# A change to a kernel

A Trainium2 kernel in raw Bass. Each change is traced through the code before it is run; then its result is given, and at the end why.

## The inputs

The reference program's inputs, by name, type and shape:

~~~text
x: float32 [4, 512, 256]
cond_256: float32 [4, 64]
L0_cond_Wqkv: float32 [768, 256]
L0_cond_bqkv: float32 [768]
L0_cond_Wout: float32 [256, 256]
L0_cond_bout: float32 [256]
L0_cond_Wc1: float32 [256, 320]
L0_cond_bc1: float32 [256]
L0_cond_Wc2: float32 [16, 256]
L0_cond_bc2: float32 [16]
L0_cond_We1: float32 [256, 64]
L0_cond_be1: float32 [256]
L0_cond_We2: float32 [256, 256]
L0_cond_be2: float32 [256]
L0_cond_ln_g: float32 [256]
L0_cond_ln_b: float32 [256]
L1_cond_q_right: float32 [4, 64]
L1_cond_spectral_gate: float32 [1, 1, 1, 64]
~~~

## The kernel

This version passes the check below. Parts that the changes do not touch are left out, as marked.

~~~python
from contextlib import ExitStack
import concourse.bass as bass
from concourse import mybir
ALU = mybir.AluOpType
ACT = mybir.ActivationFunctionType
AX_X = mybir.AxisListType.X
F32 = mybir.dt.float32
F32R = mybir.dt.float32r
P = 128
B, S, E = 4, 512, 256
H, HD, CD = 16, 16, 64
KT = E // P
IT = S // P
HG = 4
G = H // HG
GF = HG * HD
VW = 32
FI = 0.3 * 0.7
COH_EPS = 1e-8
LN_EPS = 1e-5
SCALE = float(HD) ** -0.5
STEPS = G * IT * HG
GS = IT * HG
LEAD = 24
RING = 8
CUT = 14
TERMS = 4
ZERO_ROW = TERMS * HD
MAX_ROW = ZERO_ROW + 1
ROWS = MAX_ROW + 1
FRONT_OWN = [(1, "coh0"), (2, "coh1"), (5, "v3"), (8, "z"), (9, "max1")]
FRONT_TAIL = [(6, "tokens3"), (10, "back1"), (11, "out0"), (13, "out1")]
REST_OWN = [(16, "field"), (23, "tokens0"), (25, "max2"), (39, "tokens1"), (41, "max3"), (43, "back0"),
            (55, "tokens2")]
REST_NEXT = [(20, "q0"), (21, "k0"), (27, "v0"), (42, "v1"), (45, "q1"), (47, "k1"), (57, "max0"), (59, "v2")]
SETUP = ["cond", "q0", "k0", "field_pre", "q1", "k1", "v0", "v1", "v2", "field_pair", "field_logits",
         "max0"]
SETUP_MAX_STEP = 18
class Pass:
    def __init__(self, jobs, before, turn):
        self.order = [(name, b) for _, name, b in jobs]
        self.names = [name for name, _ in self.order]
        self.before, self.turn = before, turn
    def bank(self, job):
        return (self.before + self.names.index(job)) % 2
    def uses(self, job):
        return (self.before + self.names.index(job)) // 2 + PER_PASS // 2 * self.turn
    def ahead(self, job):
        n = self.names.index(job)
        return self.order[n - 2] if n >= 2 else None
def jobs_of(b, own_front, tail, own_rest, following):
    jobs = []
    if own_rest:
        jobs += [(t, name, b) for t, name in REST_OWN]
    if following:
        jobs += [(t, name, b + 1) for t, name in REST_NEXT]
    if tail:
        jobs += [(STEPS + t, name, b) for t, name in FRONT_TAIL]
    if own_front:
        jobs += [(STEPS + t, name, b + 1) for t, name in FRONT_OWN]
    return sorted(jobs, key=lambda job: job[0])
FIRST = Pass([(0, name, 0) for name in SETUP] + [(1, name, 0) for _, name in FRONT_OWN], 0, 0)
PER_PASS = len(FRONT_OWN + FRONT_TAIL + REST_OWN + REST_NEXT)
assert PER_PASS % 2 == 0
def loop_pass(r):
    return Pass(jobs_of(r, True, True, True, True), len(FIRST.order), r)
LAST = Pass(jobs_of(B - 1, False, True, True, False), len(FIRST.order), B - 1)
ROW_BV, ROW_BOUT, ROW_Q, ROW_GATE, ROW_BC2, ROW_BE2, ROW_LNG, ROW_LNB, ROW_END = (
# ... lines 69 to 71 left out
LEFT = [[(1, 0), (-1, 1), (-1, 2), (-1, 3)], [(1, 1), (1, 0), (-1, 3), (1, 2)],
        [(1, 2), (1, 3), (1, 0), (-1, 1)], [(1, 3), (-1, 2), (1, 1), (1, 0)]]
RIGHT = [[(1, 0), (1, 1), (1, 2), (1, 3)], [(-1, 1), (1, 0), (-1, 3), (1, 2)],
         [(-1, 2), (1, 3), (1, 0), (-1, 1)], [(-1, 3), (-1, 2), (1, 1), (1, 0)]]
def wait(eng, sem, value):
    if not (isinstance(value, int) and value <= 0):
        eng.wait_ge(sem, value)
def build(nc, x, xT, wqkvT, wc1T, wc2T, we2T, woutT, w64, rows, cols, pe_table, identity, fill, out):
    with ExitStack() as ctx:
        def sb(name, shape, dt=F32):
            return ctx.enter_context(nc.sbuf_tensor(name, shape, dt))
        def sem(name):
            return ctx.enter_context(nc.semaphore(name))
        w_raw = sb("w_raw", [P, KT, 1024])
        w_hi = sb("w_hi", [P, KT, 1024], F32R)
        w_lo = sb("w_lo", [P, KT, 1024], F32R)
        we2 = sb("we2", [P, KT, E])
        wo = sb("wo", [P, KT, E])
        wf = sb("wf", [P, KT, E])
        wc2 = sb("wc2", [P, KT, H])
        c64 = sb("c64", [CD, W64_END])
        row = sb("row", [P, ROW_END])
        col = sb("col", [P, COL_END])
        pe_tab = sb("pe_tab", [P, S])
        ident = sb("ident", [P, P])
        x_tok = sb("x_tok", [P, IT, E])
        x_raw = sb("x_raw", [P, KT, S])
        x_hi = sb("x_hi", [P, KT, S], F32R)
        x_lo = sb("x_lo", [P, KT, S], F32R)
        qk_hi = sb("qk_hi", [P, 2, S], F32R)
        qk_lo = sb("qk_lo", [P, 2, S], F32R)
        stack = sb("stack", [ROWS, 2, H, S], F32R)
        vals = sb("vals", [P, IT, H, VW])
        hT = sb("hT", [P, KT, S])
        zz = sb("zz", [P, IT * H])
        ez = sb("ez", [P, IT * H])
        coh = sb("coh", [P, IT, H])
        maxima = sb("maxima", [P, 2, GS])
        max_rows = sb("max_rows", [GS, P], F32R)
        probs = sb("probs", [P, RING, S])
        o_raw = sb("o_raw", [P, 2, S])
        den = sb("den", [P, IT, HG])
        rden = sb("rden", [P, IT, HG])
        o_tok = sb("o_tok", [P, IT, E])
        oT = sb("oT", [P, KT, S])
        y = sb("y", [P, IT, E])
        out_sb = sb("out_sb", [P, IT, E])
        q_all = sb("q_all", [P, 2, 2, 4, CD])
        q_s2 = sb("q_s2", [P, 2, 2, CD])
# ... lines 121 to 129 left out
        now = sb("now", [P, KT])
        fld = sb("fld", [B, 3, E])
        fstat = sb("fstat", [B, 8])
        fexp = sb("fexp", [B, S])
        fpair = sb("fpair", [B, P])
        fpairT = sb("fpairT", [P, B])
        fvec = sb("fvec", [P, KT])
        fa_now = pe_tab
        field_row = sb("field_row", [1, E])
        def bank(name):
            return ctx.enter_context(nc.psum_tensor(name, [P, S], F32))
        smax_ps = [bank(f"smax_ps{i}") for i in range(2)]
        st_ps = [bank(f"st_ps{i}") for i in range(2)]
        o_ps = [bank(f"o_ps{i}") for i in range(2)]
        job_ps = [bank(f"job_ps{i}") for i in range(2)]
        scratch = nc.dram_tensor("qk_scratch", (2, 4, P, S), F32, kind="Internal").ap()
        fa_rows = nc.dram_tensor("fa_rows", (B, S), F32, kind="Internal").ap()
        fill_copy = nc.dram_tensor("fill_copy", (2, S), F32, kind="Internal").ap()
        ld_wqk, ld_col, ld_wv, ld_w64, ld_row = map(sem, ("ld_wqk", "ld_col", "ld_wv", "ld_w64", "ld_row"))
        ld_we2, ld_wc2, ld_ident, ld_pe, ld_wo, ld_fill = map(
            sem, ("ld_we2", "ld_wc2", "ld_ident", "ld_pe", "ld_wo", "ld_fill"))
        ld_x, ld_tok = sem("ld_x"), sem("ld_tok")
        w_split, x_hi_done, x_lo_done = sem("w_split"), sem("x_hi_done"), sem("x_lo_done")
        job_filled = [sem(f"job_filled{i}") for i in range(2)]
        q_hi_done, q_lo_done, qk_written = sem("q_hi_done"), sem("q_lo_done"), sem("qk_written")
        stack_loaded = [sem(f"stack_loaded{g}") for g in range(G)]
        smax_filled, smax_reduced = sem("smax_filled"), sem("smax_reduced")
        max_rows_done, max_loaded = sem("max_rows_done"), sem("max_loaded")
        st_filled, exp_done, av_done, o_raw_done = sem("st_filled"), sem("exp_done"), sem("av_done"), sem("o_raw_done")
        v_ready, v_blank = sem("v_ready"), sem("v_blank")
        h_ready, z_done, ez_done, coh_done = sem("h_ready"), sem("z_done"), sem("ez_done"), sem("coh_done")
        norm_step, fvec_done, oT_ready = sem("norm_step"), sem("fvec_done"), sem("oT_ready")
        y_done, out_ready, out_stored = sem("y_done"), sem("out_ready"), sem("out_stored")
        now_done, pool_step, field_step = sem("now_done"), sem("pool_step"), sem("field_step")
        hE_done, fstat_done, frstd_done, fpair_done = sem("hE_done"), sem("fstat_done"), sem("frstd_done"), sem("fpair_done")
        fpairT_done, fmax_done, fexp_done, fatt_done = map(
            sem, ("fpairT_done", "fmax_done", "fexp_done", "fatt_done"))
        fa_written, fa_loaded = sem("fa_written"), sem("fa_loaded")
        field_row_filled, field_row_done = sem("field_row_filled"), sem("field_row_done")
        wf_done, rows_filled = sem("wf_done"), sem("rows_filled")
        def read_out(job, b):
            n = int(job[-1]) if job[-1].isdigit() else 0
            return {
                "q": (q_lo_done, 4 * b + 2 * n + 1), "k": (q_lo_done, 4 * b + 2 * n + 2),
                "v": (v_ready, G * b + n + 1), "max": (max_rows_done, G * b + n + 1),
                "coh": (h_ready, KT * b + n + 1), "z": (z_done, b + 1), "field": (fvec_done, b + 1),
                "tokens": (norm_step, 3 * (G * b + n) + 3), "back": (oT_ready, KT * b + n + 1),
                "out": (out_ready, 2 * b + n + 1), "cond": (hE_done, 4), "field_pre": (field_step, 1),
                "field_pair": (fpairT_done, 1), "field_logits": (fexp_done, 1),
            }[job.rstrip("0123")]
        def job_bank(p, job):
            return job_ps[p.bank(job)], job_filled[p.bank(job)]
        block = ctx.enter_context(nc.Block())
        @block.sync
        def _(sp):
            qk_w = wqkvT.rearrange("(k p) n -> p k n", p=P)
            sp.dma_start(w_raw[:, :, 0:2 * E], qk_w[:, :, 0:2 * E]).then_inc(ld_wqk, 16)
            sp.dma_start(row[:, :], rows.to_broadcast([P, ROW_END])).then_inc(ld_row, 16)
            sp.dma_start(w_raw[:, :, 2 * E:3 * E], qk_w[:, :, 2 * E:3 * E]).then_inc(ld_wv, 16)
            sp.dma_start(w_raw[:, :, 3 * E:4 * E],
                         wc1T[0:E, :].rearrange("(k p) n -> p k n", p=P)).then_inc(ld_wv, 16)
            def load_x(b):
                wait(sp, x_lo_done, b)
                sp.dma_start(x_raw[:, :, :], xT.rearrange("(k p) (b s) -> b p k s", p=P, b=B)[
                    bass.ds(b, 1)].rearrange("o p k s -> (o p) k s") if not isinstance(b, int) else
                    xT.rearrange("(k p) (b s) -> b p k s", p=P, b=B)[b]).then_inc(ld_x, 16)
            def load_tokens(b):
                wait(sp, y_done, b)
                src = x.rearrange("b (i p) e -> b p i e", p=P)
                src = src[b] if isinstance(b, int) else src[bass.ds(b, 1)].rearrange("o p i e -> (o p) i e")
                sp.dma_start(x_tok[:, :, :], src).then_inc(ld_tok, 16)
            def write_qk(b, half):
                wait(sp, q_lo_done, 4 * b + 2 * half + 2)
                dst = scratch[half].rearrange("n p s -> p n s")
                sp.dma_start(dst[:, 0:2, :], qk_hi[:, :, :].bitcast(F32)).then_inc(qk_written, 16)
                sp.dma_start(dst[:, 2, :], qk_lo[:, 1, :].bitcast(F32)).then_inc(qk_written, 16)
                sp.dma_start(dst[:, 3, :], qk_lo[:, 0, :].bitcast(F32)).then_inc(qk_written, 16)
            def read_stack(b, g):
                half, first = g // 2, (g % 2) * HG * HD
                wait(sp, st_filled, STEPS * (b - 1) + GS * (g + 1) if not isinstance(b, int) or b else 0)
                if g % 2 == 0:
                    wait(sp, qk_written, 48 * (2 * b + half + 1))
                src = scratch[half][:, first:first + GF, :].rearrange("n (h r) s -> r n h s", r=HD)
                dst = stack[:, :, g * HG:(g + 1) * HG, :].bitcast(F32)
                q_terms, k_terms = (0, 0, 3, 3), (1, 2, 1, 2)
                for t in range(TERMS):
                    for side, term in ((0, q_terms[t]), (1, k_terms[t])):
                        sp.dma_start(dst[t * HD:(t + 1) * HD, side], src[:, term]).then_inc(stack_loaded[g], 16)
            def store(b):
                for half in range(2):
                    wait(sp, out_ready, 2 * b + half + 1)
                    dst = out.rearrange("b (i p) e -> b p i e", p=P)
                    dst = dst[b] if isinstance(b, int) else dst[bass.ds(b, 1)].rearrange("o p i e -> (o p) i e")
                    sp.dma_start(dst[:, 2 * half:2 * half + 2, :],
                                 out_sb[:, 2 * half:2 * half + 2, :]).then_inc(out_stored, 16)
            def load_field(b):
                wait(sp, oT_ready, KT * b)
                if isinstance(b, int):
                    sp.wait_ge(fa_written, 16)
                    src = fa_rows[b:b + 1]
                else:
                    src = fa_rows[bass.ds(b, 1)]
                sp.dma_start(fa_now[:, :], src.to_broadcast([P, S])).then_inc(fa_loaded, 16)
            write_qk(0, 0)
            read_stack(0, 0)
# ... lines 235 to 250 left out
                read_stack(r + 1, 3)
                store(r)
                sp.wait_ge(out_stored, 32 * (r + 1))
                load_field(r + 1)
            store(B - 1)
            sp.wait_ge(out_stored, 16 * 2 * B)
        @block.gpsimd
        def _(pool):
            count = [0]
            def chain(ins):
                ins.then_inc(pool_step, 1)
                count[0] += 1
                pool.wait_ge(pool_step, count[0])
            def x_low(b):
                wait(pool, x_hi_done, b + 1)
                nc.gpsimd.tensor_tensor(x_lo[:, :, :], x_raw[:, :, :], x_hi[:, :, :].bitcast(F32),
                                        ALU.subtract).then_inc(x_lo_done, 1)
            x_low(0)
            nc.gpsimd.memset(fstat[:, 7:8], -0.5).then_inc(pool_step, 1)
            chain(nc.gpsimd.memset(q_half[:, :, :], -0.5))
            count[0] += 1
            pool.wait_ge(pool_step, 2)
            pool.wait_ge(fstat_done, 1)
            nc.gpsimd.tensor_tensor(fstat[:, 4:5], fstat[:, 3:4], fstat[:, 7:8], ALU.pow).then_inc(frstd_done, 1)
            pool.wait_ge(ld_row, 16)
            q_in = row[:, ROW_Q:ROW_Q + 2 * E].rearrange("p (n c d) -> p n c d", n=2, c=4)
            chain(nc.gpsimd.tensor_tensor(q_sq[:, :, :, :], q_in, q_in, ALU.mult))
            chain(nc.gpsimd.tensor_tensor(q_s2[:, :, :, :], q_sq[:, :, 0:2, :], q_sq[:, :, 2:4, :], ALU.add))
            chain(nc.gpsimd.tensor_tensor(q_ss[:, :, :], q_s2[:, :, 0, :], q_s2[:, :, 1, :], ALU.add))
            chain(nc.gpsimd.tensor_scalar(q_ss[:, :, :], q_ss[:, :, :], 1e-8, None, ALU.add))
            chain(nc.gpsimd.tensor_tensor(q_ss[:, :, :], q_ss[:, :, :], q_half[:, :, :], ALU.pow))
            chain(nc.gpsimd.tensor_tensor(q_ss[:, 1, :], q_ss[:, 1, :], row[:, ROW_GATE:ROW_GATE + CD], ALU.mult))
            for n in range(2):
                chain(nc.gpsimd.tensor_tensor(q_all[:, 0, n, :, :], q_in[:, n],
                                              q_ss[:, n, :].unsqueeze(1).to_broadcast([P, 4, CD]), ALU.mult))
            chain(nc.gpsimd.tensor_scalar(q_all[:, 1, :, :, :], q_all[:, 0, :, :, :], -1.0, None, ALU.mult))
            pool.wait_ge(w_split, 4)
            for c in range(4):
                for k in range(4):
                    s, n = LEFT[c][k]
                    nc.gpsimd.tensor_copy(left[:, k, c, :], q_all[:, (1 - s) // 2, 0, n, :]).then_inc(pool_step, 1)
                    s, n = RIGHT[k][c]
                    nc.gpsimd.tensor_copy(right[:, k, c, :], q_all[:, (1 - s) // 2, 1, n, :]).then_inc(pool_step, 1)
                    count[0] += 2
            pool.wait_ge(pool_step, count[0])
            for k in range(4):
                dst = amap if k == 0 else prod
                chain(nc.gpsimd.tensor_tensor(
                    dst[:, :, :, :], left[:, k].unsqueeze(2).to_broadcast([P, 4, 4, CD]),
                    right[:, k].unsqueeze(1).to_broadcast([P, 4, 4, CD]), ALU.mult))
                if k:
                    chain(nc.gpsimd.tensor_tensor(amap[:, :, :, :], amap[:, :, :, :], prod[:, :, :, :], ALU.add))
            diagonal = amap[:, :, :, :].rearrange("p c k d -> p (c k) d")[:, 0:16:5, :]
            chain(nc.gpsimd.tensor_scalar(diagonal, diagonal, 1.0, None, ALU.add))
            def apply_map(dst, tmp, src, n):
                d4 = dst.rearrange("p i (c d) -> p i c d", c=4)
                t4 = tmp.rearrange("p i (c d) -> p i c d", c=4)
                s4 = src.rearrange("p i (c d) -> p i c d", c=4)
                for k in range(4):
                    yield (d4 if k == 0 else t4, amap[:, :, k].unsqueeze(1).to_broadcast([P, n, 4, CD]),
                           s4[:, :, k].unsqueeze(2).to_broadcast([P, n, 4, CD]))
            tmp = prod[:, :, :, :].rearrange("p a b d -> p a (b d)")
            pool.wait_ge(ld_wo, 16)
            for k, (dst, a, s) in enumerate(apply_map(wf[:, :, :], tmp[:, 0:KT], wo[:, :, :], KT)):
                chain(nc.gpsimd.tensor_tensor(dst, a, s, ALU.mult))
                if k in (1, 2):
                    chain(nc.gpsimd.tensor_tensor(wf[:, :, :], wf[:, :, :], tmp[:, 0:KT], ALU.add))
            nc.gpsimd.tensor_tensor(wf[:, :, :], wf[:, :, :], tmp[:, 0:KT], ALU.add).then_inc(wf_done, 1)
            pool.wait_ge(wf_done, 1)
            base = count[0]
            def y_map(b):
                n = [base + 7 * b]
                def link(ins):
                    ins.then_inc(pool_step, 1)
                    n[0] = n[0] + 1
                    pool.wait_ge(pool_step, n[0])
                wait(pool, y_done, b)
                wait(pool, ld_tok, 16 * (b + 1))
                link(nc.gpsimd.tensor_tensor(x_tok[:, :, :], x_tok[:, :, :],
                                             row[:, ROW_BOUT:ROW_BOUT + E].unsqueeze(1).to_broadcast([P, IT, E]),
                                             ALU.add))
                wait(pool, out_ready, 2 * b)
                for k, (dst, a, s) in enumerate(apply_map(y[:, :, :], tmp, x_tok[:, :, :], IT)):
                    link(nc.gpsimd.tensor_tensor(dst, a, s, ALU.mult))
                    if k in (1, 2):
                        link(nc.gpsimd.tensor_tensor(y[:, :, :], y[:, :, :], tmp, ALU.add))
                nc.gpsimd.tensor_tensor(y[:, :, :], y[:, :, :], tmp, ALU.add).then_inc(y_done, 1)
            y_map(0)
            with pool.Fori(0, B - 1) as r:
                x_low(r + 1)
                y_map(r + 1)
        @block.scalar
        def _(act):
            act.dma_start(x_raw[:, :, :], xT.rearrange("(k p) (b s) -> b p k s", p=P, b=B)[0]).then_inc(ld_x, 16)
            act.dma_start(col[:, :], cols).then_inc(ld_col, 16)
            act.dma_start(c64[:, :], w64).then_inc(ld_w64, 16)
            act.dma_start(we2[:, :, :], we2T.rearrange("(k p) n -> p k n", p=P)).then_inc(ld_we2, 16)
            act.dma_start(fill_copy, fill).then_inc(ld_fill, 16)
            act.dma_start(ident[:, :], identity).then_inc(ld_ident, 16)
            act.dma_start(pe_tab[:, :], pe_table).then_inc(ld_pe, 16)
            act.dma_start(wc2[:, :, :], wc2T.rearrange("(k p) n -> p k n", p=P)).then_inc(ld_wc2, 16)
            act.dma_start(wo[:, :, :], woutT.rearrange("(k p) n -> p k n", p=P)).then_inc(ld_wo, 16)
            act.wait_ge(ld_fill, 16)
            act.dma_start(stack[ZERO_ROW:ZERO_ROW + 1].bitcast(F32).rearrange("o a h s -> o (a h) s"),
                          fill_copy[0:1, :].unsqueeze(1).to_broadcast([1, 2 * H, S])).then_inc(rows_filled, 16)
            act.dma_start(stack[MAX_ROW:ROWS, 1].bitcast(F32),
                          fill_copy[1:2, :].unsqueeze(1).to_broadcast([1, H, S])).then_inc(rows_filled, 16)
            def filled(p, job):
                ps, done = job_bank(p, job)
                wait(act, done, p.uses(job) + 1)
                return ps
            def x_high(b):
                wait(act, ld_x, 16 * (b + 1))
                wait(act, v_ready, 4 * b)
                nc.scalar.activation(x_hi[:, :, :], x_raw[:, :, :], ACT.Copy).then_inc(x_hi_done, 1)
            def qk_high(p, b, side, half):
                job = "qk"[side] + str(half)
                ps = filled(p, job)
                wait(act, qk_written, 48 * (2 * b + half))
                m = 2 * side + half
                nc.scalar.activation(qk_hi[:, side, :], ps[:, :], ACT.Identity,
                                     bias=col[:, COL_BQK + m:COL_BQK + m + 1]).then_inc(q_hi_done, 1)
            def max_row(p, b, g):
                ps = filled(p, f"max{g}")
                wait(act, max_loaded, 16 * (G * b + g))
                nc.scalar.activation(max_rows[:, :], ps[0:GS, 0:P], ACT.Copy, scale=-1.0).then_inc(max_rows_done, 1)
                wait(act, max_rows_done, G * b + g + 1)
                wait(act, stack_loaded[g], 128 * (b + 1))
                act.dma_start(stack[MAX_ROW:ROWS, 0, g * HG:(g + 1) * HG, :].bitcast(F32)
                              .rearrange("o h (i p) -> o (h i) p", p=P),
                              max_rows[:, :].bitcast(F32)).then_inc(max_loaded, 16)
            def coherence_hidden(p, b, blk):
                ps = filled(p, f"coh{blk}")
                wait(act, now_done, b + 1)
                nc.scalar.activation(hT[:, blk, :], ps[:, :], ACT.Tanh, bias=now[:, blk:blk + 1]).then_inc(h_ready, 1)
            def coherence_exp(b):
                wait(act, z_done, b + 1)
                nc.scalar.activation(ez[:, :], zz[:, :], ACT.Exp, scale=-1.0).then_inc(ez_done, 1)
            def attention_out(b, g):
                wait(act, av_done, IT * (G * b + g + 1))
                nc.scalar.activation(o_raw[:, g % 2, :], o_ps[g % 2][:, :], ACT.Copy).then_inc(o_raw_done, 1)
            def exponentials(b, t):
                wait(act, st_filled, STEPS * b + t + 1)
                if t % HG == 0:
                    wait(act, av_done, (STEPS * b + t) // HG - 1 if isinstance(b, int)
                         else (STEPS // HG) * b + t // HG - 1)
                nc.scalar.activation(probs[:, t % RING, :], st_ps[t % 2][:, :], ACT.Exp,
                                     scale=SCALE).then_inc(exp_done, 1)
# ... lines 399 to 416 left out
                            x_high(b + 1)
                        if t in (21, 22):
                            qk_high(p, b + 1, t - 21, 0)
                        if t in (46, 48):
                            qk_high(p, b + 1, (t - 46) // 2, 1)
                        if t == 58:
                            max_row(p, b + 1, 0)
                    if t in (20, 36, 52):
                        attention_out(b, t // GS - 1)
                    if t in (26, 42):
                        max_row(p, b, (t + 6) // GS)
                    exponentials(b, t)
            x_high(0)
            act.wait_ge(ld_col, 16)
            for half in range(2):
                for side in range(2):
                    qk_high(FIRST, 0, side, half)
            ps = filled(FIRST, "field_logits")
            act.wait_ge(fmax_done, 1)
            nc.scalar.activation(fexp[:, :], ps[0:B, :], ACT.Exp, bias=fstat[:, 5:6],
                                 accum_out=fstat[:, 6:7]).then_inc(fexp_done, 1)
            max_row(FIRST, 0, 0)
            front(FIRST, 0, True, False)
            with act.Fori(0, B - 1) as r:
                p = loop_pass(r)
                rest(p, r, True)
                front(p, r + 1, True, True)
            rest(LAST, B - 1, False)
            front(LAST, B, False, True)
        @block.vector
        def _(dve):
            def filled(p, job):
                ps, done = job_bank(p, job)
                wait(dve, done, p.uses(job) + 1)
                return ps
            def qk_low(p, b, side, half):
                ps = filled(p, "qk"[side] + str(half))
                m = 2 * side + half
                wait(dve, q_hi_done, 4 * b + 2 * half + side + 1)
                nc.vector.scalar_tensor_tensor(out=qk_lo[:, side, :], in0=ps[:, :],
                                               scalar=col[:, COL_BQK + m:COL_BQK + m + 1],
                                               in1=qk_hi[:, side, :].bitcast(F32),
                                               op0=ALU.add, op1=ALU.subtract).then_inc(q_lo_done, 1)
            def values(p, b, g):
                ps = filled(p, f"v{g}")
                wait(dve, av_done, IT * (G * (b - 1) + g + 1) if not isinstance(b, int) or b else 0)
                nc.vector.tensor_tensor(
                    vals[:, :, g * HG:(g + 1) * HG, 0:HD],
                    ps[:, 0:IT * GF].rearrange("p (i h d) -> p i h d", i=IT, h=HG),
                    row[:, ROW_BV + g * GF:ROW_BV + (g + 1) * GF].rearrange("p (h d) -> p h d", h=HG)
                    .unsqueeze(1).to_broadcast([P, IT, HG, HD]), ALU.add).then_inc(v_ready, 1)
            def coherence_sum(p, b):
                ps = filled(p, "z")
                nc.vector.tensor_tensor(
                    zz[:, :].rearrange("p (i h) -> p i h", i=IT),
                    ps[:, 0:IT * H].rearrange("p (i h) -> p i h", i=IT),
                    row[:, ROW_BC2:ROW_BC2 + H].unsqueeze(1).to_broadcast([P, IT, H]), ALU.add).then_inc(z_done, 1)
            def coherence(b):
                wait(dve, ez_done, b + 1)
                nc.vector.tensor_scalar(coh[:, :, :].rearrange("p i h -> p (i h)"), ez[:, :],
                                        COH_EPS / (1.0 - FI), (1.0 + COH_EPS) / (1.0 - FI),
                                        ALU.mult, ALU.add).then_inc(coh_done, 1)
            def normalise(p, b, g):
# ... lines 480 to 487 left out
                nc.vector.tensor_tensor(
                    o_tok[:, :, g * GF:(g + 1) * GF].rearrange("p i (h d) -> p i h d", h=HG),
                    t4[:, :, :, 0:HD], rden[:, :, :].unsqueeze(3).to_broadcast([P, IT, HG, HD]),
                    ALU.mult).then_inc(norm_step, 1)
            def field_row_copy(p, b):
                wait(dve, field_row_filled, b + 1)
                nc.vector.tensor_copy(field_row[:, :], job_bank(p, "field")[0][0:1, 0:E]).then_inc(field_row_done, 1)
            def field_out(p, b):
                ps = filled(p, "field")
                nc.vector.tensor_copy(fvec[:, :], ps[:, E:E + KT]).then_inc(fvec_done, 1)
            def condition(b):
                src = percond[:, b, :] if isinstance(b, int) else percond[:, bass.ds(b, 1), :].rearrange("p o n -> p (o n)")
                nc.vector.tensor_copy(now[:, :], src).then_inc(now_done, 1)
            def attention_back(p, b, blk):
                ps = filled(p, f"back{blk}")
                wait(dve, fvec_done, b + 1)
                wait(dve, fa_loaded, 16 * (b + 1))
                nc.vector.scalar_tensor_tensor(out=oT[:, blk, :], in0=fa_now[:, :], scalar=fvec[:, blk:blk + 1],
                                               in1=ps[:, :], op0=ALU.mult, op1=ALU.add).then_inc(oT_ready, 1)
            def output(p, b, half):
                ps = filled(p, f"out{half}")
                wait(dve, y_done, b + 1)
                nc.vector.tensor_tensor(
                    out_sb[:, 2 * half:2 * half + 2, :], ps[:, :].rearrange("p (i e) -> p i e", i=2),
                    y[:, 2 * half:2 * half + 2, :], ALU.add).then_inc(out_ready, 1)
            def reduce_scores(b, u):
                g, n = u // GS, u % GS
                wait(dve, smax_filled, STEPS * b + u + 1)
                nc.vector.tensor_reduce(maxima[:, g % 2, n:n + 1], smax_ps[u % 2][:, :], AX_X,
                                        ALU.max).then_inc(smax_reduced, 1)
            def lead(b, t, following):
                u = t + LEAD
                if u < STEPS:
                    reduce_scores(b, u)
                elif following:
                    reduce_scores(b + 1, u - STEPS)
# ... lines 524 to 546 left out
                        field_row_copy(p, b)
                    if t == 19:
                        field_out(p, b)
                    if following:
                        if t == 20:
                            condition(b + 1)
                        if t in (22, 23):
                            qk_low(p, b + 1, t - 22, 0)
                        if t in (28, 43, 60):
                            values(p, b + 1, {28: 0, 43: 1, 60: 2}[t])
                        if t in (47, 49):
                            qk_low(p, b + 1, (t - 47) // 2, 1)
                    if t in (24, 40, 56):
                        normalise(p, b, t // GS - 1)
                    if t == 44:
                        attention_back(p, b, 0)
                    lead(b, t, following)
            for n, (c0, c1, loaded, v) in enumerate(((0, 2 * E, ld_wqk, 16), (2 * E, 4 * E, ld_wv, 32))):
                dve.wait_ge(loaded, v)
                nc.vector.tensor_copy(w_hi[:, :, c0:c1], w_raw[:, :, c0:c1]).then_inc(w_split, 1)
                dve.wait_ge(w_split, 2 * n + 1)
                nc.vector.tensor_tensor(w_lo[:, :, c0:c1], w_raw[:, :, c0:c1], w_hi[:, :, c0:c1].bitcast(F32),
                                        ALU.subtract).then_inc(w_split, 1)
                if n == 0:
                    nc.vector.memset(vals[:, :, :, :], 0.0).then_inc(v_blank, 1)
                    dve.wait_ge(v_blank, 1)
                    nc.vector.memset(vals[:, :, :, HD:HD + 1], 1.0).then_inc(v_blank, 1)
            dve.wait_ge(ld_col, 16)
            ps = filled(FIRST, "cond")
            for blk in range(KT):
                nc.vector.tensor_scalar(percond[:, :, blk], ps[:, blk * B:(blk + 1) * B],
                                        col[:, COL_BC1 + blk:COL_BC1 + blk + 1], None, ALU.add).then_inc(hE_done, 1)
                nc.vector.tensor_scalar(hE[:, blk, :], ps[:, (KT + blk) * B:(KT + blk + 1) * B],
                                        col[:, COL_BE1 + blk:COL_BE1 + blk + 1], 0.0,
                                        ALU.add, ALU.max).then_inc(hE_done, 1)
# ... lines 582 to 584 left out
            def chain(ins):
                steps[0] += 1
                ins.then_inc(field_step, 1)
                dve.wait_ge(field_step, steps[0])
# ... lines 589 to 610 left out
            ps = filled(FIRST, "field_logits")
            nc.vector.tensor_reduce(fstat[:, 5:6], ps[0:B, :], AX_X, ALU.max, negate=True).then_inc(fmax_done, 1)
            dve.wait_ge(fexp_done, 1)
            chain(nc.vector.reciprocal(fstat[:, 0:1], fstat[:, 6:7]))
# ... lines 615 to 617 left out
            for u in range(LEAD):
                reduce_scores(0, u)
            front(FIRST, 0, True, False)
            with dve.Fori(0, B - 1) as r:
                p = loop_pass(r)
                rest(p, r, True)
                front(p, r + 1, True, True)
            rest(LAST, B - 1, False)
            front(LAST, B, False, True)
        @block.tensor
        def _(pe):
            def claim(p, job):
                ahead = p.ahead(job)
                if ahead:
                    wait(pe, *read_out(*ahead))
                elif p is not FIRST:
                    b = p.order[0][1]
                    for sem_value in (read_out("z", b), read_out("max1", b),
                                      (smax_reduced, STEPS * b + CUT + LEAD + 1)):
                        wait(pe, *sem_value)
                return job_bank(p, job)
            def split_product(out_ap, stat, mov):
                n = 0
                for k in range(KT):
                    for a, c in ((0, 0), (1, 0), (0, 1)):
                        ins = nc.tensor.matmul(out_ap, stat(a, k), mov(c, k), start=(n == 0), stop=(n == 3 * KT - 1))
                        n += 1
                return ins
            w = (w_hi, w_lo)
            xs = (x_hi, x_lo)
            def project(p, job, c0):
                ps, done = claim(p, job)
                split_product(ps[:, :], lambda a, k: w[a][:, k, c0:c0 + P], lambda c, k: xs[c][:, k, :]).then_inc(done, 1)
            def queries_keys(p, b, side, half):
                wait(pe, x_hi_done, b + 1)
                wait(pe, x_lo_done, b + 1)
                project(p, "qk"[side] + str(half), side * E + half * P)
            def coherence_hidden(p, blk):
                project(p, f"coh{blk}", 3 * E + blk * P)
            def values(p, g):
                ps, done = claim(p, f"v{g}")
                c0 = 2 * E + g * GF
                for i in range(IT):
                    ins = split_product(ps[:, i * GF:(i + 1) * GF], lambda a, k: xs[a][:, k, i * P:(i + 1) * P],
                                        lambda c, k: w[c][:, k, c0:c0 + GF])
                ins.then_inc(done, 1)
            def coherence_out(p, b):
                ps, done = claim(p, "z")
                wait(pe, h_ready, 2 * b + 2)
                for i in range(IT):
                    for k in range(KT):
                        ins = nc.tensor.matmul(ps[:, i * H:(i + 1) * H], hT[:, k, i * P:(i + 1) * P], wc2[:, k, :],
                                               start=(k == 0), stop=(k == KT - 1))
                ins.then_inc(done, 1)
            def maxima_rows(p, b, g):
                ps, done = claim(p, f"max{g}")
                wait(pe, smax_reduced, STEPS * b + GS * (g + 1))
                nc.tensor.transpose(ps[0:GS, 0:P], maxima[:, g % 2, :], ident[:, :]).then_inc(done, 1)
            def field_out(p, b):
                ps, done = claim(p, "field")
                wait(pe, v_ready, G * b + G)
                for i in range(IT):
                    ins = nc.tensor.matmul(ps[0:1, 0:E], vals[:, i, 0, HD:HD + 1], vals[:, i, :, 0:HD],
                                           start=(i == 0), stop=(i == IT - 1))
                ins.then_inc(field_row_filled, 1)
            def field_column(p, b):
                ps, done = job_bank(p, "field")
                wait(pe, field_row_done, b + 1)
                for blk in range(KT):
                    ins = nc.tensor.matmul(ps[:, E + blk:E + blk + 1], field_row[:, blk * P:(blk + 1) * P],
                                           ident[0:1, 0:1], start=True, stop=True)
                ins.then_inc(done, 1)
            def by_tokens(p, b, g):
                ps, done = claim(p, f"tokens{g}")
                wait(pe, o_raw_done, G * b + g + 1)
                for i in range(IT):
                    ins = nc.tensor.transpose(ps[:, i * P:(i + 1) * P], o_raw[:, g % 2, i * P:(i + 1) * P], ident[:, :])
                ins.then_inc(done, 1)
            def by_features(p, b, blk):
                ps, done = claim(p, f"back{blk}")
                wait(pe, norm_step, 3 * (G * b + 2 * blk + 2))
                for i in range(IT):
                    ins = nc.tensor.transpose(ps[:, i * P:(i + 1) * P], o_tok[:, i, blk * P:(blk + 1) * P], ident[:, :])
                ins.then_inc(done, 1)
            def output(p, b, half):
                ps, done = claim(p, f"out{half}")
                wait(pe, oT_ready, 2 * b + 2)
                for n in range(2):
                    i = 2 * half + n
                    for k in range(KT):
                        ins = nc.tensor.matmul(ps[:, n * E:(n + 1) * E], oT[:, k, i * P:(i + 1) * P], wf[:, k, :],
                                               start=(k == 0), stop=(k == KT - 1))
                ins.then_inc(done, 1)
            def scores_for_max(b, u):
                g, n = u // GS, u % GS
                h, i = g * HG + n // IT, n % IT
                if n == 0:
                    wait(pe, stack_loaded[g], 128 * (b + 1))
                wait(pe, smax_reduced, STEPS * b + u - 1)
                nc.tensor.matmul(smax_ps[u % 2][:, :], stack[0:ZERO_ROW + 1, 0, h, i * P:(i + 1) * P],
                                 stack[0:ZERO_ROW + 1, 1, h, :], start=True, stop=True).then_inc(smax_filled, 1)
            def lead(b, t, following):
                u = t + LEAD
                if u < STEPS:
                    scores_for_max(b, u)
                elif following:
                    scores_for_max(b + 1, u - STEPS)
            def scores(b, t):
                g, j, h = t // GS, t % GS // HG, t // GS * HG + t % HG
                if t % GS == 0:
                    wait(pe, max_loaded, 16 * (G * b + g + 1))
                wait(pe, exp_done, STEPS * b + t - 1)
                nc.tensor.matmul(st_ps[t % 2][:, :], stack[:, 1, h, j * P:(j + 1) * P], stack[:, 0, h, :],
                                 start=True, stop=True).then_inc(st_filled, 1)
            def weigh_values(b, n):
                g, j = n // IT, n % IT
                wait(pe, exp_done, STEPS * b + HG * (n + 1))
                if j == 0:
                    wait(pe, v_ready, G * b + g + 1)
                for h in range(HG):
                    ins = nc.tensor.matmul(o_ps[g % 2][h * VW:(h + 1) * VW, :], vals[:, j, g * HG + h, :],
                                           probs[:, (HG * n + h) % RING, :], start=(j == 0), stop=(j == IT - 1))
                ins.then_inc(av_done, 1)
# ... lines 741 to 793 left out
            for n, c0 in enumerate((W64_C1, W64_C1 + P, W64_E1, W64_E1 + P)):
                ins = nc.tensor.matmul(ps[:, n * B:(n + 1) * B], c64[:, c0:c0 + P], c64[:, W64_COND:W64_END],
                                       start=True, stop=True)
            ins.then_inc(done, 1)
            pe.wait_ge(w_split, 2)
# ... lines 799 to 802 left out
            ps, done = claim(FIRST, "field_pre")
            for k in range(KT):
                ins = nc.tensor.matmul(ps[0:B, 0:E], hE[:, k, :], we2[:, k, :], start=(k == 0), stop=(k == KT - 1))
            ins.then_inc(done, 1)
            queries_keys(FIRST, 0, 0, 1)
            queries_keys(FIRST, 0, 1, 1)
            pe.wait_ge(w_split, 4)
            for g in range(3):
                values(FIRST, g)
            pe.wait_ge(ld_ident, 16)
            pe.wait_ge(fpair_done, 1)
            ps, done = claim(FIRST, "field_pair")
            nc.tensor.transpose(ps[:, 0:B], fpair[:, :], ident[0:B, 0:B]).then_inc(done, 1)
            pe.wait_ge(fpairT_done, 1)
            pe.wait_ge(ld_pe, 16)
            ps, done = claim(FIRST, "field_logits")
            nc.tensor.matmul(ps[0:B, :], fpairT[:, :], pe_tab[:, :], start=True, stop=True).then_inc(done, 1)
            pe.wait_ge(rows_filled, 32)
            pe.wait_ge(ld_wc2, 16)
            pe.wait_ge(v_blank, 2)
            for u in range(LEAD):
                if u == SETUP_MAX_STEP:
                    maxima_rows(FIRST, 0, 0)
                scores_for_max(0, u)
            front(FIRST, 0, True, False)
            pe.wait_ge(wf_done, 1)
            with pe.Fori(0, B - 1) as r:
                p = loop_pass(r)
                rest(p, r, True)
                front(p, r + 1, True, True)
            rest(LAST, B - 1, False)
            front(LAST, B, False, True)
def kernel(x, cond_256, L0_cond_Wqkv, L0_cond_bqkv, L0_cond_Wout, L0_cond_bout, L0_cond_Wc1, L0_cond_bc1,
           L0_cond_Wc2, L0_cond_bc2, L0_cond_We1, L0_cond_be1, L0_cond_We2, L0_cond_be2, L0_cond_ln_g,
           L0_cond_ln_b, L1_cond_q_right, L1_cond_spectral_gate):
    import numpy as np
    import concourse.bacc as bacc
    from concourse.bass_utils import run_bass_kernel_spmd
    f = lambda a: np.asarray(a)
    inv = np.float32(10000.0) ** (np.arange(0, E, 2, dtype=np.float32) / np.float32(E))
    table = np.sin(np.arange(S, dtype=np.float32)[None, :] / inv[:, None]).astype(np.float32)
    w64 = np.concatenate([f(L0_cond_We1).T, f(L0_cond_Wc1)[:, E:].T, f(cond_256).T], axis=1)
    rows = np.concatenate([f(L0_cond_bqkv)[2 * E:], f(L0_cond_bout), f(cond_256).ravel(), f(L1_cond_q_right).ravel(),
                           f(L1_cond_spectral_gate).ravel(), f(L0_cond_bc2), f(L0_cond_be2), f(L0_cond_ln_g),
                           f(L0_cond_ln_b)])[None, :]
    cols = np.concatenate([f(L0_cond_bqkv)[:2 * E].reshape(4, P), f(L0_cond_bc1).reshape(2, P),
                           f(L0_cond_be1).reshape(2, P)]).T
    arrays = {
        "x": f(x), "xT": f(x).reshape(B * S, E).T, "wqkvT": f(L0_cond_Wqkv).T, "wc1T": f(L0_cond_Wc1).T,
        "wc2T": f(L0_cond_Wc2).T, "we2T": f(L0_cond_We2).T, "woutT": f(L0_cond_Wout).T, "w64": w64,
        "rows": rows, "cols": cols, "pe_table": table, "identity": np.eye(P, dtype=np.float32),
        "fill": np.stack([np.zeros(S, np.float32), np.ones(S, np.float32)]),
    }
    arrays = {name: np.ascontiguousarray(a) for name, a in arrays.items()}
    nc = bacc.Bacc("TRN2", target_bir_lowering=False, num_devices=1)
    aps = [nc.dram_tensor(name, a.shape, F32, kind="ExternalInput").ap() for name, a in arrays.items()]
    out = nc.dram_tensor("out", (B, S, E), F32, kind="ExternalOutput").ap()
    build(nc, *aps, out)
    return run_bass_kernel_spmd(nc, [arrays], core_ids=[0]).results[0]["out"]
~~~

## The check

Each version is built for the chip and then run in the instruction-level simulator with its race detector on. The run must end, and the outputs must be finite and agree with the reference within bounds. A version can fail by a data race, a semaphore race, a deadlock, NaN or inf, wrong values, a read of memory that it has not written, or a refusal by the build. The simulator fills memory that was never written with NaN and refuses most reads of bytes that still belong to an earlier tile.

## Change 1, to the kernel above

~~~diff
--- before.py
+++ after.py
@@ -26,8 +26,7 @@
 CUT = 14
 TERMS = 4
 ZERO_ROW = TERMS * HD
-MAX_ROW = ZERO_ROW + 1
-ROWS = MAX_ROW + 1
+MAX_ROW = P - 1
 FRONT_OWN = [(1, "coh0"), (2, "coh1"), (5, "v3"), (8, "z"), (9, "max1")]
 FRONT_TAIL = [(6, "tokens3"), (10, "back1"), (11, "out0"), (13, "out1")]
 REST_OWN = [(16, "field"), (23, "tokens0"), (25, "max2"), (39, "tokens1"), (41, "max3"), (43, "back0"),
@@ -100,7 +99,7 @@
         x_lo = sb("x_lo", [P, KT, S], F32R)
         qk_hi = sb("qk_hi", [P, 2, S], F32R)
         qk_lo = sb("qk_lo", [P, 2, S], F32R)
-        stack = sb("stack", [ROWS, 2, H, S], F32R)
+        stack = sb("stack", [P, 2, H, S], F32R)
         vals = sb("vals", [P, IT, H, VW])
         hT = sb("hT", [P, KT, S])
         zz = sb("zz", [P, IT * H])
@@ -144,7 +143,7 @@
         job_ps = [bank(f"job_ps{i}") for i in range(2)]
         scratch = nc.dram_tensor("qk_scratch", (2, 4, P, S), F32, kind="Internal").ap()
         fa_rows = nc.dram_tensor("fa_rows", (B, S), F32, kind="Internal").ap()
-        fill_copy = nc.dram_tensor("fill_copy", (2, S), F32, kind="Internal").ap()
+        fill_copy = nc.dram_tensor("fill_copy", (1, S), F32, kind="Internal").ap()
         ld_wqk, ld_col, ld_wv, ld_w64, ld_row = map(sem, ("ld_wqk", "ld_col", "ld_wv", "ld_w64", "ld_row"))
         ld_we2, ld_wc2, ld_ident, ld_pe, ld_wo, ld_fill = map(
             sem, ("ld_we2", "ld_wc2", "ld_ident", "ld_pe", "ld_wo", "ld_fill"))
@@ -166,7 +165,8 @@
             sem, ("fpairT_done", "fmax_done", "fexp_done", "fatt_done"))
         fa_written, fa_loaded = sem("fa_written"), sem("fa_loaded")
         field_row_filled, field_row_done = sem("field_row_filled"), sem("field_row_done")
-        wf_done, rows_filled = sem("wf_done"), sem("rows_filled")
+        wf_done, ones_filled = sem("wf_done"), sem("ones_filled")
+        zeros_dve, zeros_pool = sem("zeros_dve"), sem("zeros_pool")
         def read_out(job, b):
             n = int(job[-1]) if job[-1].isdigit() else 0
             return {
@@ -179,6 +179,8 @@
             }[job.rstrip("0123")]
         def job_bank(p, job):
             return job_ps[p.bank(job)], job_filled[p.bank(job)]
+        def blank_rows(eng, g):
+            return eng.memset(stack[ZERO_ROW:P, :, g * HG:(g + 1) * HG, :].bitcast(F32), 0.0)
         block = ctx.enter_context(nc.Block())
         @block.sync
         def _(sp):
@@ -265,7 +267,10 @@
                 wait(pool, x_hi_done, b + 1)
                 nc.gpsimd.tensor_tensor(x_lo[:, :, :], x_raw[:, :, :], x_hi[:, :, :].bitcast(F32),
                                         ALU.subtract).then_inc(x_lo_done, 1)
+            blank_rows(nc.gpsimd, 1).then_inc(zeros_pool, 1)
             x_low(0)
+            for g in range(2, G):
+                blank_rows(nc.gpsimd, g).then_inc(zeros_pool, 1)
             nc.gpsimd.memset(fstat[:, 7:8], -0.5).then_inc(pool_step, 1)
             chain(nc.gpsimd.memset(q_half[:, :, :], -0.5))
             count[0] += 1
@@ -351,10 +356,10 @@
             act.dma_start(wc2[:, :, :], wc2T.rearrange("(k p) n -> p k n", p=P)).then_inc(ld_wc2, 16)
             act.dma_start(wo[:, :, :], woutT.rearrange("(k p) n -> p k n", p=P)).then_inc(ld_wo, 16)
             act.wait_ge(ld_fill, 16)
-            act.dma_start(stack[ZERO_ROW:ZERO_ROW + 1].bitcast(F32).rearrange("o a h s -> o (a h) s"),
-                          fill_copy[0:1, :].unsqueeze(1).to_broadcast([1, 2 * H, S])).then_inc(rows_filled, 16)
-            act.dma_start(stack[MAX_ROW:ROWS, 1].bitcast(F32),
-                          fill_copy[1:2, :].unsqueeze(1).to_broadcast([1, H, S])).then_inc(rows_filled, 16)
+            act.wait_ge(zeros_dve, 1)
+            act.wait_ge(zeros_pool, G - 1)
+            act.dma_start(stack[MAX_ROW:P, 1].bitcast(F32),
+                          fill_copy.unsqueeze(1).to_broadcast([1, H, S])).then_inc(ones_filled, 16)
             def filled(p, job):
                 ps, done = job_bank(p, job)
                 wait(act, done, p.uses(job) + 1)
@@ -376,7 +381,7 @@
                 nc.scalar.activation(max_rows[:, :], ps[0:GS, 0:P], ACT.Copy, scale=-1.0).then_inc(max_rows_done, 1)
                 wait(act, max_rows_done, G * b + g + 1)
                 wait(act, stack_loaded[g], 128 * (b + 1))
-                act.dma_start(stack[MAX_ROW:ROWS, 0, g * HG:(g + 1) * HG, :].bitcast(F32)
+                act.dma_start(stack[MAX_ROW:P, 0, g * HG:(g + 1) * HG, :].bitcast(F32)
                               .rearrange("o h (i p) -> o (h i) p", p=P),
                               max_rows[:, :].bitcast(F32)).then_inc(max_loaded, 16)
             def coherence_hidden(p, b, blk):
@@ -561,6 +566,7 @@
                     if t == 44:
                         attention_back(p, b, 0)
                     lead(b, t, following)
+            blank_rows(nc.vector, 0).then_inc(zeros_dve, 1)
             for n, (c0, c1, loaded, v) in enumerate(((0, 2 * E, ld_wqk, 16), (2 * E, 4 * E, ld_wv, 32))):
                 dve.wait_ge(loaded, v)
                 nc.vector.tensor_copy(w_hi[:, :, c0:c1], w_raw[:, :, c0:c1]).then_inc(w_split, 1)
@@ -714,8 +720,8 @@
                 if n == 0:
                     wait(pe, stack_loaded[g], 128 * (b + 1))
                 wait(pe, smax_reduced, STEPS * b + u - 1)
-                nc.tensor.matmul(smax_ps[u % 2][:, :], stack[0:ZERO_ROW + 1, 0, h, i * P:(i + 1) * P],
-                                 stack[0:ZERO_ROW + 1, 1, h, :], start=True, stop=True).then_inc(smax_filled, 1)
+                nc.tensor.matmul(smax_ps[u % 2][:, :], stack[0:MAX_ROW, 0, h, i * P:(i + 1) * P],
+                                 stack[0:MAX_ROW, 1, h, :], start=True, stop=True).then_inc(smax_filled, 1)
             def lead(b, t, following):
                 u = t + LEAD
                 if u < STEPS:
@@ -817,7 +823,7 @@
             pe.wait_ge(ld_pe, 16)
             ps, done = claim(FIRST, "field_logits")
             nc.tensor.matmul(ps[0:B, :], fpairT[:, :], pe_tab[:, :], start=True, stop=True).then_inc(done, 1)
-            pe.wait_ge(rows_filled, 32)
+            pe.wait_ge(ones_filled, 16)
             pe.wait_ge(ld_wc2, 16)
             pe.wait_ge(v_blank, 2)
             for u in range(LEAD):
@@ -851,7 +857,7 @@
         "x": f(x), "xT": f(x).reshape(B * S, E).T, "wqkvT": f(L0_cond_Wqkv).T, "wc1T": f(L0_cond_Wc1).T,
         "wc2T": f(L0_cond_Wc2).T, "we2T": f(L0_cond_We2).T, "woutT": f(L0_cond_Wout).T, "w64": w64,
         "rows": rows, "cols": cols, "pe_table": table, "identity": np.eye(P, dtype=np.float32),
-        "fill": np.stack([np.zeros(S, np.float32), np.ones(S, np.float32)]),
+        "fill": np.ones((1, S), np.float32),
     }
     arrays = {name: np.ascontiguousarray(a) for name, a in arrays.items()}
     nc = bacc.Bacc("TRN2", target_bir_lowering=False, num_devices=1)
~~~

### Trace

1. The diff, hunk by hunk.
 - Constants: `MAX_ROW` goes from 65 to `P - 1` = 127 and `ROWS` goes away. `ZERO_ROW` stays 4*16 = 64.
 - `stack` becomes [128, 2, 16, 512] F32R.
 - `fill_copy` shrinks to (1, 512).
 - Semaphore `rows_filled` is replaced by `ones_filled`, `zeros_dve`, `zeros_pool`.
 - New helper `blank_rows(eng, g)`: a memset of partitions 64..127, both sides, four heads.
 - gpsimd: `blank_rows` for g=1 before `x_low(0)`, for g=2 and 3 after it.
 - scalar: two new waits, then one DMA of ones into row 127, side 1. The DMA of zeros is gone.
 - `max_row`: its destination is row 127, side 0.
 - vector: `blank_rows` for g=0 first of all.
 - tensor: `scores_for_max` contracts over rows 0..126.
 - tensor: the wait becomes `ones_filled` >= 16.
 - host: `fill` is np.ones((1, S)).

2. Space and names. A partition of `stack` holds 2*16*512*4 = 65,536 bytes whether 66 or 128 partitions are named, since the allocation takes the bytes on all partitions. No growth. Printed uses of `ROWS` and `rows_filled` are all replaced; lines left out cannot be checked.

3. Is the memset legal? `stack[ZERO_ROW:P, :, g * HG:(g + 1) * HG, :].bitcast(F32)` starts at partition 64 and spans 64 partitions, with free dims 2 x (4*512). It is an SBUF write of a 4-byte dtype by VectorE or GpSimd, and both may write SBUF. Element counts are 4,096 per partition. Closed.

4. Does every row have a writer? Rows 0..63 come from `read_stack`: t=0..3 writes `dst[t * HD:(t + 1) * HD, side]`, up to row 63. Rows 64..127 get zeros: heads 0..3 from vector, 4..15 from gpsimd. Row 127 side 1 then gets ones, and row 127 side 0 gets the negated maxima. `scores_for_max` reads rows 0..126 on both sides: 64 products plus 63 products of zero by zero, so the value is unchanged. `scores` reads all 128: rows 64..126 add zero, row 127 adds 1 * (-max). The contraction is correct, and K=128 fits the array.

5. Can the row DMAs collide with the memsets? The ones DMA writes row 127, which the memsets cover as well. It is issued after `act.wait_ge(zeros_dve, 1)` and `act.wait_ge(zeros_pool, G - 1)`, with G = 4, so after all four memsets. The `max_row` DMAs are later on the same queue, behind the same waits, so zeros cannot land over maxima. The ones and maxima DMAs touch different sides. `read_stack` DMAs write partitions 0..63, disjoint from 64..127. No race here.

6. Who increments `zeros_pool`, and when? The target is 3. On gpsimd the order is:
 - `blank_rows(nc.gpsimd, 1).then_inc(zeros_pool, 1)`, value 1;
 - `x_low(0)`, which begins with `wait(pool, x_hi_done, b + 1)`, so `x_hi_done` >= 1;
 - `for g in range(2, G)`: g=2 gives 2, g=3 gives 3.
 The value 3 is thus reached only after gpsimd has passed `x_hi_done` >= 1. The `wait` helper drops only integer values <= 0; here the value is 1, so the wait is emitted.

7. Who increments `x_hi_done`? The printed code has one place: `x_high(b)` on scalar, `nc.scalar.activation(x_hi[:, :, :], x_raw[:, :, :], ACT.Copy).then_inc(x_hi_done, 1)`. Its first call is `x_high(0)`, below the definitions in the scalar block. Is it before or after the new waits? The scalar stream runs: nine DMA starts, `act.wait_ge(ld_fill, 16)`, `act.wait_ge(zeros_dve, 1)`, `act.wait_ge(zeros_pool, G - 1)`, the ones DMA, then only `def` bodies, then `x_high(0)`. The definitions emit nothing where they stand. The left-out lines 399 to 416 lie among these definitions, inside the bodies of `front` and `rest`, which are called later still.

8. Running it by hand. Start: `zeros_pool` = 0, `x_hi_done` = 0.
 - vector: `blank_rows(nc.vector, 0)` waits on nothing, `zeros_dve` = 1.
 - scalar: `ld_fill` reaches 16, `zeros_dve` >= 1 passes, `zeros_pool` >= 3 blocks.
 - gpsimd: g=1 memset completes, `zeros_pool` = 1, then `x_hi_done` >= 1 blocks.
 Scalar needs two more increments from gpsimd; gpsimd needs one increment from scalar. Each stands in front of the other's producer in its own in-order stream.

9. Could a reordering release it? The Trainium skill's architecture overview gives each engine its own instruction stream with its own program counter, synchronised only through semaphores, and its PSUM page calls the ScalarE, VectorE and GpSimdE queues strict FIFO. So neither the g=2 memset nor `x_high(0)` can pass the blocked wait in front of it. The x load does not help: `ld_x` reaches 16, but the activation that uses it is never issued. The cycle does not depend on timing.

10. Did the old code have this edge? There the scalar block waited only on `ld_fill`, produced by its own earlier DMA, and then reached `x_high(0)`. The two zeros waits are the new edges. The `zeros_dve` one is harmless; only `zeros_pool` at 3 closes a cycle. A target of 1 would have been met, but heads 8..15 would not be covered by it.

11. Knock-on on the others. Tensor's `queries_keys` waits `x_hi_done` >= 1 and stops; `write_qk(0, 0)` on sync waits `q_lo_done` >= 2 and stops; vector stalls once it needs a queries/keys bank. None of them can feed `zeros_pool` or `x_hi_done`.

12. The remaining places. `pool_step` counts are untouched, since `blank_rows` uses its own semaphore. `fill_copy.unsqueeze(1).to_broadcast([1, H, S])` goes from (1, 512) to [1, 16, 512], matching `stack[MAX_ROW:P, 1]`. `ones_filled` gets 16 from one DMA and tensor waits 16, which also carries the order of the zeros to tensor. These close.

13. Weighing. Data, shapes, space and the memory ordering hold. The circular wait between scalar (`zeros_pool` >= 3) and gpsimd (`x_hi_done` >= 1) occurs on every schedule, near the start, before any output. No earlier race or build fault was found. The forecast is a deadlock.

Verdict before the run: it deadlocks (chance of passing: 2 in 100).

### Result

The version deadlocked.

~~~text
DeadlockException: Deadlock detected!
simulate(): machine quiescent with 10 timeline(s) still parked — deadlock:
  Core 0: ACT waits for PL, PL waits for ACT.
  The program has branches, so an instruction said to be still to come may never run.
  Core 0: ACT is stuck at I-402 (DMACopy, kernel.py:361): zeros_pool (Sem163) is 1 and must be >= 3. PL I-229 (Memset, kernel.py:183) would add 1, but comes 1 instruction after I-228, where PL is stuck; 1 more instruction would add to it.
  Core 0: PL is stuck at I-228 (TensorTensor, kernel.py:268): x_hi_done (Sem114) is 0 and must be >= 1. ACT I-404 (Activation, kernel.py:370) would add 1, but comes 2 instructions after I-402, where ACT is stuck; 1 more instruction would add to it.
  Core 0: PE is stuck at I-1732 (EventSemaphore, just before kernel.py:649): x_hi_done (Sem114) is 0 and must be >= 1. ACT I-404 (Activation, kernel.py:370) would add 1, but comes 2 instructions after I-402, where ACT is stuck; 1 more instruction would add to it.
  Core 0: DVE is stuck at I-1061 (EventSemaphore, just before kernel.py:461): job_filled1 (Sem117) is 0 and must be >= 1. PE I-1738 (Matmult, kernel.py:649) would add 1, but comes 6 instructions after I-1732, wh
~~~

## Trying a fix

Step 8 found it: ACT is stuck at I-402 with zeros_pool 1 of 3, PL at I-228 with x_hi_done 0 of 1. The repair must put `x_high(0)` ahead of the `zeros_pool` wait; moving scalar's ones DMA keeps `x_low(0)` early. The DVE line is cut.

~~~diff
--- before.py
+++ after.py
@@ -356,9 +356,4 @@
             act.dma_start(wc2[:, :, :], wc2T.rearrange("(k p) n -> p k n", p=P)).then_inc(ld_wc2, 16)
             act.dma_start(wo[:, :, :], woutT.rearrange("(k p) n -> p k n", p=P)).then_inc(ld_wo, 16)
-            act.wait_ge(ld_fill, 16)
-            act.wait_ge(zeros_dve, 1)
-            act.wait_ge(zeros_pool, G - 1)
-            act.dma_start(stack[MAX_ROW:P, 1].bitcast(F32),
-                          fill_copy.unsqueeze(1).to_broadcast([1, H, S])).then_inc(ones_filled, 16)
             def filled(p, job):
                 ps, done = job_bank(p, job)
@@ -433,4 +428,9 @@
                     exponentials(b, t)
             x_high(0)
+            act.wait_ge(ld_fill, 16)
+            act.wait_ge(zeros_dve, 1)
+            act.wait_ge(zeros_pool, G - 1)
+            act.dma_start(stack[MAX_ROW:P, 1].bitcast(F32),
+                          fill_copy.unsqueeze(1).to_broadcast([1, H, S])).then_inc(ones_filled, 16)
             act.wait_ge(ld_col, 16)
             for half in range(2):
~~~

With `x_high(0)` issued first, `x_hi_done` reaches 1, gpsimd finishes `x_low(0)` and its two remaining memsets, and `zeros_pool` reaches 3. The ones DMA still follows all four memsets and precedes every `max_row` DMA, and tensor still waits for `ones_filled`. No count or space total changes. The remaining risk is a fault that the early stop hid, in the wider `stack` reads or the left-out lines; it weighs little. Chance of passing: 90 in 100.

The patched version failed with a data race.

~~~text
RaceCondition: Serialization hazard (Pool instruction with Q7 core 0 writing SBUF partitions 64-79 then Pool instruction with Q7 core 4 writing SBUF partitions 64-79): the earlier instruction is Pool instruction #5 and engine Pool is only synchronized with Pool instructions through #4 when the current instruction issues; two Q7 cores both reading, or both writing, the same 16 SBUF partitions at the same time can corrupt data and hang the Pool engine (seen on trn2 hardware). Make the Pool engine wait for the earlier instruction's completion before it issues the current one.
Earlier instruction:
I-226 :  PL Memset out=[dt.float32@stack_set+1050624:[[16384, 64], [8192, 2], [1, 2048]]] mode=Const constant=0  update:S[zeros_pool]++1
Current instruction:
[cut]
~~~

### A second try, on top of the first

The deadlock is gone, so the first cause held; the run now shows a race it hid. I-226 is the `blank_rows(nc.gpsimd, 1)` memset. Its operand starts at partition 64, so Q7 core 0 writes partitions 64-79. The current instruction is cut, but `x_low(0)` follows on Pool and starts at partition 0, so core 4 writes them. Between the two Pool waits only for `x_hi_done`, which says nothing of the memset. The change's memsets from partition 64 set this off. The same slip stands twice more: `x_low(0)` before the g=2 memset, and the last memset before the `q_half` memset, likely 128 partitions as its declaration is left out. Memsets g=2 and g=3 share a start. The repair has to supply a completion wait at each switch: `zeros_pool` 1, `x_lo_done` 1, `zeros_pool` 3.

~~~diff
--- before.py
+++ after.py
@@ -269,7 +269,10 @@
                                         ALU.subtract).then_inc(x_lo_done, 1)
             blank_rows(nc.gpsimd, 1).then_inc(zeros_pool, 1)
+            pool.wait_ge(zeros_pool, 1)
             x_low(0)
+            pool.wait_ge(x_lo_done, 1)
             for g in range(2, G):
                 blank_rows(nc.gpsimd, g).then_inc(zeros_pool, 1)
+            pool.wait_ge(zeros_pool, G - 1)
             nc.gpsimd.memset(fstat[:, 7:8], -0.5).then_inc(pool_step, 1)
             chain(nc.gpsimd.memset(q_half[:, :, :], -0.5))
~~~

Each switch of start partition on Pool now follows completion of the earlier instruction, so no two Q7 cores meet on the same 16 partitions. All three counts come from Pool instructions ahead of their waits, so no cycle can form, and later increments are ordered after the waits. No space is added. A fault further on, in the wider matmuls or the left-out lines, could still show; the printed lines give no sign of one. Chance of passing: 88 in 100.

The patched version passed the check.

The run confirms that the deadlock and the reported race are gone; the patched version was not run on a chip. It cures both. The "must" of the first try is too strong: the memsets for g=2 and g=3 issued ahead of `x_low(0)` would also have broken the cycle. The last two waits were not tested alone, and the one before `q_half` rests partly on a declaration left out. The patch gives up overlap between Q7 cores where Pool's start partition switches, and the four first `qk_high` calls now wait for Pool's memsets.

## Why change 1 failed

A wait placed in an in-order stream must not stand before the instruction that its own producer needs. That follows from the code's order and from each engine having its own stream, joined only by semaphores. The earlier kernel waited there on `ld_fill` alone, fed by scalar's own DMA. A chip would hang too (not run).

The second fault has another rule. The GPSIMD page of the Trainium skill says that consecutive Pool instructions are no barrier between Q7 cores: a core may begin the next instruction while others still work on the last. In a Pool compute instruction the cores are counted from the operand's start partition, so an operand from partition 64 and one from partition 0 that reaches past partition 64 give the same 16 partitions to different cores. A completion wait or an explicit drain must stand between two such instructions when both read, or both write, those partitions. The earlier kernel had no memsets from partition 64 among these lines.

The trace in hindsight. The forecast of a deadlock was right, and steps 6 to 8 decided it: the target 3, the value 1, and `x_high(0)` behind the wait.

Step 13 is false where it says that the memory ordering holds. Step 5 compared the memsets with DMAs only; no step compared them with their neighbours on Pool. The deadlock hid that race, because `x_low(0)` was never issued.

Step 7 inferred that the left-out lines sit inside function bodies. The first message settles the point that matters, since I-404 is two instructions after I-402. Step 11's stall of the vector engine is borne out by `job_filled1` at 0. Steps 4 and 5, on the rows and the row DMAs, are supported in the simulator by the patched version, which keeps the same rows and memsets.

To carry over. When a wait for another engine's work is added in an in-order stream, list every wait that engine meets before its last needed increment, and check that none is fed, directly or through other engines, by an instruction behind the new wait. When a Pool instruction gets a new start partition, check the Pool instructions before and after it, not only the adjacent ones, for partitions that fall to a different Q7 core with no completion wait between.
